# A change to a kernel

A Trainium2 kernel in raw Bass. Each change is traced through the code before it is run; then its result is given, and at the end why.

## The inputs

From the reference program:

~~~python
kernel_name = 'mk_gps_d1_gnn_r8_17e58e'
~~~

The reference program's inputs, by name, type and shape:

~~~text
x: float32 [1250, 512]
src: int32 [21250]
dst: int32 [21250]
edge_weight: float32 [21250]
L0_gnn_Wm: float32 [512, 256]
L0_gnn_bm: float32 [256]
L0_gnn_W1: float32 [512, 128]
L0_gnn_b1: float32 [128]
L0_gnn_gamma: float32 [128]
L0_gnn_beta: float32 [128]
L0_gnn_W2: float32 [128, 512]
L0_gnn_b2: float32 [512]
L0_mix_Wq: float32 [512, 512]
L0_mix_bq: float32 [512]
L0_mix_Wk: float32 [512, 512]
L0_mix_bk: float32 [512]
L0_mix_Wv: float32 [512, 512]
L0_mix_bv: float32 [512]
L0_mix_Wp: float32 [512, 512]
L0_mix_bp: float32 [512]
L0_ffn_Ws: float32 [512, 8]
L0_ffn_bs: float32 [8]
L0_ffn_W1: float32 [8, 512, 256]
L0_ffn_b1: float32 [8, 256]
L0_ffn_W2: float32 [8, 256, 512]
L0_ffn_b2: float32 [8, 512]
~~~

## The kernel

This version passes the check below. Parts that the changes do not touch are left out, as marked.

~~~python
from contextlib import ExitStack
import numpy as np
import concourse.bass as bass
import concourse.mybir as mybir
F32 = mybir.dt.float32
I32 = mybir.dt.int32
I16 = mybir.dt.int16
F16 = mybir.dt.float16
BF16 = mybir.dt.bfloat16
F32R = mybir.dt.float32r
ALU = mybir.AluOpType
ACT = mybir.ActivationFunctionType
X = mybir.AxisListType.X
N, D, NE = 1250, 512, 21250
TP, NT = 125, 10
KD = D // 128
H, DH = 8, 64
MD, GH = D // 2, D // 4
E, F = 8, 256
KF = F // 128
EC = NE // TP
CH = 128
# ... lines 23 to 31 left out
NB = NT * NW
# ... lines 33 to 35 left out
NCH = (NE + NB * (CH - 1)) // CH + 1
SLOTS = NCH * CH
RW = 2
# ... lines 39 to 41 left out
RS, VT, VD = 6, 5, 3
# ... lines 43 to 45 left out
WT = 3
PB, DB = 4, 4
# ... lines 48 to 56 left out
DT = 6
CONSTS, CW = {}, 0
for _n, _w in (("ident", 128), ("ones", 128), ("cols", WIN), ("buck", NB), ("chunks", 2), ("trash", 1),
# ... lines 60 to 63 left out
for _n, _w in (("before", 128), ("buck", 2 * NB), ("cols", WIN), ("ones", 128)):
# ... lines 65 to 72 left out
for _n, _w in (("gamma", 1), ("beta", 1), ("g1", 1), ("b1", KF * E), ("ws", KD * E), ("w2g", D)):
# ... lines 74 to 82 left out
PAIRS = NCH // 2
# ... lines 84 to 86 left out
def build(nc, x, edge_src, edge_dst, edge_w, consts, halves, biases, small, fold, wqkv, wp, bvt, w1f, w2f, b2f, out):
    with ExitStack() as ctx:
# ... lines 89 to 92 left out
        slots = nc.dram_tensor("slots", [SLOTS, RW], F32).ap()
# ... lines 94 to 100 left out
        bv_col = sb("bv_col", [128, KD])
# ... lines 102 to 106 left out
            a, w = HALVES[name]
            return hlf[:, a:a + w]
        def bias(name):
            a, w = BIAS[name]
            return bia[0:TP, a:a + w]
        def little(name):
            a, w = SMALL[name]
            return sml[:, a:a + w]
        ident, ones = const("ident"), const("ones")
        before, zero_col = half("before"), half("before")[:, 0:1]
        base = (nc.sbuf_usable_end - 4 * REGION) // 32 * 32
        def place(name, col, shape, dt=F32):
            return nc.alloc_sbuf_tensor_at(name, shape, dt, offset=base + 4 * col)
        w_raw = place("w_raw", 0, [128, KD, WN])
        w_hi = place("w_hi", 6144, [128, KD, WP], F32R)
# ... lines 122 to 128 stand in the diff
        fld = place("fld", 29656, [128, FW])
        wp_raw = place("wp_raw", 32216, [128, KD, D])
        wp_hi = place("wp_hi", 34264, [128, KD, D], F32R)
        wp_lo = place("wp_lo", 36312, [128, KD, D], F32R)
        qT = place("qT", 0, [128, KD, N])
        ao = k_sb
        E0 = 34264
        hot = place("hot", E0, [TP, NL, NB, LC], F16)
        record = place("record", E0 + 4504, [TP, EC, RW])
        record_b = record[:, :, :].bitcast(BF16)
        s_hi = place("s_hi", E0 + 4848, [TP, EC], I32)
        slot_i = place("slot_i", E0 + 5024, [TP, EC], I32)
        row_i = place("row_i", E0 + 5200, [TP, EC], I32)
        lot_tmp = place("lot_tmp", E0 + 5376, [TP, LC])
        bucket = place("bucket", E0 + 5400, [TP, NL * LC], F16)
# ... lines 144 to 150 left out
        at_2 = place("at_2", E0 + 5496, [TP, 2, PCOLS], BF16)
        sort_v = place("sort_v", E0 + 5560, [TP, VD + 1, PCOLS], BF16)
        sort_r = place("sort_r", E0 + 5664, [TP, PCOLS])
        sort_f = place("sort_f", E0 + 5720, [TP, VT - VD, PCOLS])
        upto = place("upto", E0 + 6672, [128, NB])
        level = place("level", E0 + 6728, [TP, NB])
        zeros = place("zeros", E0 + 6784, [128, 72])
        adj = place("adj", 0, [TP, NB * AW + SPARE * BW2])
        adjw = adj[:, 0:NB * AW].rearrange("p (t w n) -> p t w n", t=NT, w=NW)
        adjT_hi = place("adjT_hi", 13560, [TP, NT, N], F32R)
        adjT_lo = [place(f"adjT_lo{w}", c, [TP, NT, WIN], F32R) for w, c in enumerate((32216, 0, 2512, 5024, 7536))]
        out_hi = place("out_hi", 34720, [TP, NT, GH], F32R)
        out_lo = place("out_lo", 29656, [TP, NT, MD], F32R)
        col_2 = place("col_2", 14560, [128, WIN, 2], BF16)
# ... lines 165 to 176 stand in the diff
        hidc = place("hidc", 26064, [128, 2, WIN])
        hido = place("hido", 40664, [128, 2, WIN])
        comb = place("comb", 36008, [TP, 2, 2, GH])
        hid = place("hid", 26568, [TP, 2, 2, GH])
        hidT = place("hidT", 27080, [128, 2, WIN])
        upd = place("upd", 27584, [TP, 2, D])
        x2T = place("x2T", 28608, [128, 2, KD, TP])
        w1_sb = [place("w1a", 36568, [128, KD // 2, E * F]), place("w1b", 20480, [128, KD // 2, E * F])]
        w2_hi = place("w2_hi", 0, [128, KF, E * D], F32R)
        w2_raw = place("w2_raw", 8192, [128, KF, E * D])
        w2_lo = place("w2_lo", 8192, [128, KF, E * D], F32R)
        b2_sb = place("b2_sb", 16384, [128, E * D])
        row_hot = place("row_hot", 25136, [TP, NT, CH], F16)
        chunk_tag = place("chunk_tag", 25776, [TP, NT, NC], F16)
# ... lines 191 to 212 left out
        hmax = sb("hmax", [TP, 2, H])
        hsum = sb("hsum", [TP, 2, H])
        hrec = sb("hrec", [TP, 2, H])
        ctxd = sb("ctxd", [128, 4, 130])
# ... lines 217 to 226 left out
        ws_sum = sb("ws_sum", [TP, E])
# ... lines 228 to 230 left out
        lmax = sb("lmax", [TP, NT])
        psm = sb("psm", [TP, NT])
        cnt_i = sb("cnt_i", [TP, 2, E], I32)
        cnt = sb("cnt", [TP, 4, E])
        ends = sb("ends", [TP, E + 1])
        pos_i = sb("pos_i", [TP, NT], I32)
        ownf = sb("ownf", [1, NC])
        own_i = sb("own_i", [1, NC], I32)
        posf = sb("posf", [TP, 2, NT])
        rc_i = sb("rc_i", [TP, 2, NT], I32)
        row_2 = sb("row_2", [TP, NT, 2], F16)
        idf = sb("idf", [128, NC])
        out_i = sb("out_i", [128, NC], I32)
        get_i = sb("get_i", [128, NC], I32)
# ... lines 245 to 252 stand in the diff
            return bank[n % 3]
        def hid_at(w):
            return bank[3 + w][:, 0:WIN]
        def hid_to(w):
            return bank[3 + w][:, 256:256 + WIN]
        def upd_at(t):
            return bank[2 + t % 2][0:TP, :]
        def x2_at(t):
            return bank[4 + t % 2]
        def piece(a, i):
            half = E * D // 2
            return a[:, i // 2, i % 2 * half:(i % 2 + 1) * half]
        w1g = fld[:, FOLD["w1g"][0]:FOLD["w1g"][0] + KD * GH].rearrange("p (a k n) -> p a k n", a=2, k=2)
        wmt = fld[:, 0:2 * D].rearrange("p (k n) -> p k n", k=2)
        bm_col = fld[:, FOLD["bm"][0]:FOLD["bm"][0] + 2]
        ld_const, ld_half, ld_edge, ld_w, ld_bias, ld_small, ld_fold = (
            sem("ld_const"), sem("ld_half"), sem("ld_edge"), sem("ld_w"), sem("ld_bias"), sem("ld_small"),
            sem("ld_fold"))
        ld_x = [sem("ld_x0"), sem("ld_x1")]
        ld_wp, ld_w1, ld_b2, ld_bias2 = sem("ld_wp"), sem("ld_w1"), sem("ld_b2"), sem("ld_bias2")
# ... lines 273 to 285 left out
        w_hi_ok, w_lo_ok, xT_lo_ok, wp_hi_ok, wp_lo_ok, aoT_lo_ok = (
            sem("w_hi_ok"), sem("w_lo_ok"), sem("xT_lo_ok"), sem("wp_hi_ok"), sem("wp_lo_ok"), sem("aoT_lo_ok"))
# ... lines 288 to 290 left out
        q_got, k_got, v_ok, m_ok = sem("q_got"), sem("k_got"), sem("v_ok"), sem("m_ok")
# ... lines 292 to 294 left out
        row_ps, row_ok = sem("row_ps"), sem("row_ok")
# ... lines 296 to 298 left out
        key_ok, sort_hot, sort_ps, table_ok, part_ok, rest_ok, col_ok, one_ok, batch_ok, chunk_ps, win_ok = (
            sem("key_ok"), sem("sort_hot"), sem("sort_ps"), sem("table_ok"), sem("part_ok"), sem("rest_ok"),
# ... lines 301 to 311 left out
            sem("log_ok"), sem("lexp_ok"), sem("route_ok"), sem("route_ps"))
        fac_ok, fac_st, id_ok, exp_of = (
            sem("fac_ok"), sem("fac_st"), sem("id_ok"), sem("exp_of"))
        w2_hi_ok, w2_lo_ok, hT_hi_ok, hT_lo_ok = (
            sem("w2_hi_ok"), sem("w2_lo_ok"), sem("hT_hi_ok"), sem("hT_lo_ok"))
        xs_ok, xsT_ps, xsT_ok, h_ps, h_ok, hc_ps, gelu_ok, y_ps, y_ok, o_ok = (
            sem("xs_ok"), sem("xsT_ps"), sem("xsT_ok"), sem("h_ps"), sem("h_ok"), sem("hc_ps"), sem("gelu_ok"),
            sem("y_ps"), sem("y_ok"), sem("o_ok"))
        v_step = sem("v_step")
        def split(eng, dst, srcs, s):
            for a, b in ((0, 112), (112, TP)):
                eng.dma_start(dst(a, b), srcs(a, b)).then_inc(s, 16)
        def batch_of(pair):
            n = next(i for i, (a, b) in enumerate(BATCHES) if a <= pair < b)
# ... lines 326 to 336 stand in the diff
            def edges(v):
                return v.rearrange("(p c) -> p c", p=TP)
            split(sp, lambda a, b: src_i[a:b], lambda a, b: edges(edge_src)[a:b], ld_edge)
            split(sp, lambda a, b: dst_i[a:b], lambda a, b: edges(edge_dst)[a:b], ld_edge)
            split(sp, lambda a, b: wraw[a:b], lambda a, b: edges(edge_w)[a:b], ld_w)
            sp.dma_start(hlf[:, :], halves).then_inc(ld_half, 16)
            sp.dma_start(cst[:, :], consts).then_inc(ld_const, 16)
            sp.wait_ge(zeros_set, 1)
            slots_v = slots.rearrange("(p a n) k -> p a (n k)", p=128, a=6)
            sp.dma_start(slots_v, zeros[:, :].unsqueeze(1).to_broadcast([128, 6, 72])).then_inc(slot_zero, 16)
            xv = x.rearrange("(t p) d -> p t d", p=TP)
            for h in range(2):
                t0 = 5 * h
                split(sp, lambda a, b: rec[a:b, t0:t0 + 5, :], lambda a, b: xv[a:b, t0:t0 + 5, :], ld_x[h])
# ... lines 351 to 356 left out
            sp.dma_start(wp_raw[:, :, :], wp).then_inc(ld_wp, 16)
            sp.dma_start(bv_col[:, :], bvt).then_inc(ld_wp, 16)
            sp.dma_start(bia[:, BIAS1:BIAS2], biases[BIAS1:BIAS2].partition_broadcast(128)).then_inc(ld_bias2, 16)
            sp.dma_start(sml[:, :], small).then_inc(ld_small, 16)
            sp.wait_ge(mix_ps, NT)
            sp.wait_ge(slot_st, 16 * P0)
            sp.dma_start(got[:, :, :], slots.rearrange("(p c) k -> p c k", p=128)).then_inc(ld_got, 16)
# ... lines 364 to 411 left out
        def _(pe):
# ... lines 413 to 424 left out
            pe.matmul(bank[4][0:TP, 0:1], ones[0:1, 0:TP], top[0:1, 2:3], start=True, stop=True).then_inc(top_row, 1)
            pe.wait_ge(count_ok, 1)
            pe.matmul(bank[3][0:TP, 256:256 + NB], ident[:, TP:TP + 1].to_broadcast([128, TP]), upto[:, :],
# ... lines 428 to 430 left out
            for k in range(2):
                mm = pe.matmul(bank[4][0:TP, 0:MD].rearrange("p (a n) -> p a n", a=2),
                               bm_col[:, k:k + 1].to_broadcast([128, TP]), w1g[:, :, k, :],
                               start=(k == 0), stop=(k == 1))
            mm.then_inc(fold_ps, 1)
            def fold_turn(m):
                for k in range(2):
                    mm = pe.matmul(bank[(5, 7)[m // 2]][:, m % 2 * MD:(m % 2 + 1) * MD].rearrange("p (a n) -> p a n", a=2),
                                   wmt[:, k, m * 128:(m + 1) * 128], w1g[:, :, k, :],
                                   start=(k == 0 and m % 2 == 0), stop=(k == 1), skip_group_check=True)
# ... lines 441 to 452 left out
            def split_product(dst, parts):
                n = 3 * len(parts)
                for i, (ab, cd) in enumerate([(u, v) for (ah, al), (bh, bl) in parts
# ... lines 456 to 458 left out
            def project(t):
                pe.wait_ge(xT_ok, t + 1)
                pe.wait_ge(xT_lo_ok, t + 1)
                for b, a, n, free, done in ((3, 0, D, q_got, q_ps), (4, D, D, k_got, k_ps),
                                            (5, 2 * D, D, v_ok, v_ps), (6, 3 * D, MD, m_ok, m_ps)):
                    if t >= 1:
                        pe.wait_ge(free, t)
                    elif b < 6:
                        pe.wait_ge(w_hi_ok, b - 2)
                        pe.wait_ge(w_lo_ok, b - 2)
# ... lines 469 to 471 left out
                        pe.wait_ge(fold_ok, 3)
                    split_product(bank[b][0:TP, 0:n],
                                  [((xT_hi[:, t % 2, k, :], xT_lo[:, t % 2, k, :]),
                                    (w_hi[:, k, a:a + n], w_lo[:, k, a:a + n])) for k in range(KD)]).then_inc(done, 1)
                    if t == 0 and b == 3:
                        fold_turn(3)
                        x_turn(1)
            def context(t):
                r = t % 2
                pe.wait_ge(soft_ok, t + 1)
                pe.wait_ge(v_ok, t + 1)
                if t >= 1:
                    pe.wait_ge(qT_ok, t)
                for k in range(KD):
# ... lines 486 to 496 stand in the diff
            for t in range(NT):
                if 1 <= t < NT - 1:
                    x_turn(t + 1)
# ... lines 500 to 517 stand in the diff
            pe.wait_ge(ctx_ok, 2)
            pe.wait_ge(qT_ok, NT)
            def attend(t):
                if t >= 2:
                    pe.wait_ge(num_used, t - 1)
                for k in range(KD):
                    mm = pe.matmul(num_at(t, k // 2)[:, k % 2, :], qT[:, k, t * TP:(t + 1) * TP],
                                   ctxd[:, k, :], start=True, stop=True)
                mm.then_inc(num_ps, 1)
            def ao_turn(t):
# ... lines 528 to 535 stand in the diff
                    mm = pe.transpose(bank[5 + t % 2][:, k * TP:(k + 1) * TP], ao[:, t % 2, k * 128:(k + 1) * 128],
                                      ident[0:TP, 0:TP])
                mm.then_inc(aoT_ps, 1)
            def mix_out(t):
                pe.wait_ge(aoT_ok, t + 1)
                if t >= 2:
                    pe.wait_ge(mix_ok, t - 1)
                pe.wait_ge(aoT_lo_ok, t + 1)
                if t == 0:
                    pe.wait_ge(wp_hi_ok, 1)
                    pe.wait_ge(wp_lo_ok, KD)
                split_product(bank[t % 2][0:TP, :],
                              [((xT_hi[:, t % 2, k, :], xT_lo[:, t % 2, k, :]),
# ... lines 549 to 556 stand in the diff
                    attend(t + 2)
                if t + 1 < NT:
                    ao_turn(t + 1)
# ... lines 560 to 566 stand in the diff
                pe.wait_ge(sort_hot, n + 1)
                pe.wait_ge(sort_act, n + 1)
                for j in range(2):
                    for v in range(VT):
                        to = bank[1][:, v * NCH:(v + 1) * NCH] if v < 2 else bank[0][:, 0:NCH]
                        mm = pe.matmul(to, row_1h[:, n % RS, v, :, j], chunk_1h[:, n % RS, :, j],
                                       start=(n == 0 and j == 0 and v in (0, 2)),
                                       stop=(n == PCOLS // 2 - 1 and j == 1 and v in (0, 1, VT - 1)), skip_group_check=True)
                mm.then_inc(sort_ps, 1)
# ... lines 576 to 581 stand in the diff
                h = 0 if c + BATCH <= TP else 1
                n = min(BATCH, NCH - c)
                pe.load(in_at[0:n], at_i[h:h + 1, c - h * HALF:c - h * HALF + n])
            def read_new(p):
                n = min(HB, PAIRS - p)
                pe.load(new_at[0:n], at_i[2:3, p:p + n])
            read_new(0)
            for p in range(PAIRS):
                if p % HB == 0:
                    read_in(2 * p)
                if p % HB == HB // 2:
                    read_new(p)
                at_new = pe.snap(new_at[p if p < HB // 2 else (p - HB // 2) % HB], min_val=512 * WB0 + RESET_AT,
                                 max_val=512 * IDLE_IN + RESET_AT)
                if p >= 3:
                    pe.wait_ge(win_ok, p - 2)
                pe.matmul(flat_banks[:, bass.ds(at_new, 1)], before, zero_col, start=True, stop=False,
                          skip_group_check=True)
# ... lines 600 to 604 left out
                for j in range(2):
                    at_in = pe.snap(in_at[(2 * p + j) % BATCH], min_val=512 * WB0, max_val=512 * (WB0 + WBANKS - 1) + AW)
                    for i in range(WT):
                        mm = pe.matmul(flat_banks[:, bass.ds(at_in, AW)], s_hot[:, n % DB, i, q, :, j],
                                       d_hot[:, n % DB, q, :, j], start=False, stop=(i == WT - 1), skip_group_check=True)
                mm.then_inc(chunk_ps, 1)
            def adj_turn(t, part_):
                n = 3 * t + part_
                lo, hi = (0, 4, 8)[part_], (4, 8, 10)[part_]
                if n >= 3:
                    pe.wait_ge(turn_v, n - 2)
                for j in range(lo, hi):
                    mm = pe.transpose(turn_at(n)[0:TP, (j - lo) * TP:(j - lo + 1) * TP],
                                      adjw[:, t, j // 2, j % 2 * TP:(j % 2 + 1) * TP], ident[0:TP, 0:TP])
                mm.then_inc(turn_ps, 1)
            def inward(t):
                for w in range(NW):
                    mm = pe.matmul(hid_at(w), msg[:, t, GH:MD], adjw[:, t, w, 0:WIN], start=(t == 0),
                                   stop=(t == NT - 1), skip_group_check=True)
# ... lines 624 to 629 stand in the diff
                    adj_turn(t, part_)
                if t % 2 == 0:
                    pe.wait_ge(in_ok, t // 2 + 1)
                inward(t)
            ws = little("ws").rearrange("p (k e) -> p k e", k=KD)
            def outward(w, half_):
                if w >= 1 and half_ == 0:
                    pe.wait_ge(hidi_ok, w)
                for j in range(5 * half_, 5 * half_ + 5):
                    cols = slice(w * WIN, (w + 1) * WIN)
                    pe.matmul(hid_to(w), out_hi[:, j, :], adjT_hi[:, j, cols], start=False, stop=False, skip_group_check=True)
                    pe.matmul(hid_to(w), out_hi[:, j, :], adjT_lo[w][:, j, :], start=False, stop=False, skip_group_check=True)
                    mm = pe.matmul(hid_to(w), out_lo[:, j, 0:GH], adjT_hi[:, j, cols], start=False,
                                   stop=(j == NT - 1), skip_group_check=True)
                if half_ == 1:
# ... lines 645 to 660 left out
            def hid_out(t):
# ... lines 662 to 664 left out
                pe.matmul(upd_at(t), hidT[:, t // 2 % 2, t % 2 * TP:(t % 2 + 1) * TP], little("w2g"),
# ... lines 666 to 674 left out
            def route(t):
                pe.wait_ge(x2T_ok, t + 1)
                for k in range(KD):
                    mm = pe.matmul(bank[6][0:TP, t * E:(t + 1) * E], x2T[:, t % 2, k, :], ws[:, k, :],
                                   start=(k == 0), stop=(k == KD - 1), skip_group_check=True)
                mm.then_inc(log_ps, 1)
            pe.wait_ge(ld_small, 16)
# ... lines 682 to 711 left out
            for t in range(NT):
                n = NT - t
                mm = pe.matmul(bank[7][0:TP, (t + 1) * E:(NT + 1) * E].rearrange("p (a e) -> p a e", a=n),
                               half("ones")[0:TP, 0:TP], oh16[:, t:t + 1, :].to_broadcast([TP, n, E]), start=(t == 0),
                               stop=False, skip_group_check=True)
            mm = pe.matmul(bank[7][0:TP, 0:NT * E], half("before")[0:TP, 0:TP], oh16[:, :, :].rearrange("p t e -> p (t e)"),
                           start=False, stop=True, skip_group_check=True)
# ... lines 719 to 773 left out
        def _(dve):
            steps = [0]
            def own_step(ins):
                ins.then_inc(v_step, 1)
                steps[0] += 1
                dve.wait_ge(v_step, steps[0])
# ... lines 780 to 790 left out
            for i, b in enumerate(MARKED):
                a = MARKED[i - 1] if i else 0
                for n in range(a, b):
                    shape = [TP, NB, LC // 2, 2]
                    last = dve.tensor_tensor(hot[:, n, :, :].rearrange("p b (c j) -> p b c j", j=2),
                                             bucket[:, n * LC:n * LC + LC].rearrange("p (c j) -> p c j", j=2).unsqueeze(1)
                                             .to_broadcast(shape),
                                             half("buck")[0:TP, :].rearrange("p (b j) -> p b j", j=2).unsqueeze(2)
                                             .to_broadcast(shape), ALU.is_equal)
                last.then_inc(hot_ok, 1)
# ... lines 801 to 842 left out
            def finish_lot(i):
# ... lines 844 to 847 left out
                dve.scalar_tensor_tensor(row_i[:, a:b], slot_i[:, a:b], float(NCH), lot_tmp[:, 0:b - a], ALU.mult,
# ... lines 849 to 866 left out
            for t in range(DT):
                last = norm_stats(t)
            own_step(last)
            def chunk_tables():
# ... lines 871 to 875 left out
                ends = prs[:, 1:2, :].to_broadcast([TP, 2, NB])
                chunks = const("chunks")[0:TP, :].unsqueeze(2).to_broadcast([TP, 2, NB])
                pair = const("chunks")[0:TP, 0:1].to_broadcast([TP, NB])
# ... lines 879 to 884 left out
                dve.tensor_copy(of_c[0:1, 3, 0:1], ones[0:1, 0:1])
# ... lines 886 to 905 left out
            def low_part(i):
                dve.wait_ge(w_hi_ok, i + 1)
                a = i * D
                dve.tensor_tensor(w_lo[:, :, a:a + D], w_raw[:, :, a:a + D], w_hi[:, :, a:a + D],
                                  ALU.subtract).then_inc(w_lo_ok, 1)
            dve.wait_ge(fold_ps, 1)
            dve.tensor_copy(bias("m"), bank[4][0:TP, 0:MD]).then_inc(fold_ok, 1)
            dve.wait_ge(std_ok, 1)
            own_step(dve.reciprocal(rstd[:, :], std[:, :]))
            dve.scalar_tensor_tensor(nmr[:, :], mv[:, :, 0], -1.0, rstd[:, :], ALU.mult, ALU.mult).then_inc(rstd_ok, 1)
            low_part(0)
            def xT_split(t):
                dve.wait_ge(xT_ok, t + 1)
                dve.tensor_tensor(xT_lo[:, t % 2, :, :], bank[0][:, 0:KD * TP].rearrange("p (k n) -> p k n", k=KD),
                                  xT_hi[:, t % 2, :, :], ALU.subtract).then_inc(xT_lo_ok, 1)
            xT_split(0)
            low_part(1)
            low_part(2)
            for i in range(2):
# ... lines 925 to 931 stand in the diff
                if t >= 2:
                    dve.wait_ge(ctx_ps, t - 1)
                heads = [a.rearrange("p (h d) -> p h d", d=DH) for a in (q_sb[:, t, :], k_sb[:, r, :])]
                def top_of(i, b, a, ps, got_):
                    dve.wait_ge(ps, t + 1)
                    dve.tensor_tensor(a, bank[3 + i][0:TP, :], bias(b), ALU.add).then_inc(got_, 1)
                    dve.wait_ge(got_, t + 1)
                    dve.tensor_reduce(hmax[:, i, :], heads[i], X, ALU.max, negate=True).then_inc(top_ok, 1)
                top_of(0, "q", q_sb[:, t, :], q_ps, q_got)
                top_of(1, "k", k_sb[:, r, :], k_ps, k_got)
                if t + 1 < NT:
                    xT_split(t + 1)
                if t == 1:
                    own_step(dve.memset(ctxd[:, :, :], 0.0))
# ... lines 946 to 953 left out
                    finish_lot(t)
                else:
                    sort_values()
                dve.wait_ge(m_ps, t + 1)
                dve.tensor_tensor(msg[:, t, :], bank[6][0:TP, 0:MD], bias("m"), ALU.add).then_inc(m_ok, 1)
                dve.wait_ge(exp_ok, 2 * t + 2)
                own_step(dve.reciprocal(hrec[:, :, :], hsum[:, :, :]))
                for i in range(2):
                    last = dve.tensor_tensor(heads[i], heads[i], hrec[:, i, :].unsqueeze(2).to_broadcast([TP, H, DH]),
                                             ALU.mult)
                last.then_inc(soft_ok, 1)
            dve.wait_ge(wp_hi_ok, 1)
            for k in range(KD):
                dve.tensor_tensor(wp_lo[:, k, :], wp_raw[:, k, :], wp_hi[:, k, :], ALU.subtract).then_inc(wp_lo_ok, 1)
# ... lines 968 to 974 stand in the diff
                dve.tensor_tensor(xT_lo[:, t % 2, :, :], bank[5 + t % 2][:, 0:KD * TP].rearrange("p (k n) -> p k n", k=KD),
                                  xT_hi[:, t % 2, :, :], ALU.subtract).then_inc(aoT_lo_ok, 1)
            def attend(t):
                dve.wait_ge(num_ps, t + 1)
                if t >= 2:
                    dve.wait_ge(aoT_ps, t - 1)
                for hf in range(2):
                    last = dve.reciprocal(rden[:, hf, :, :], num_at(t, hf)[:, :, 128:130])
                own_step(last)
                for hf in range(2):
                    last = dve.tensor_tensor(
                        ao[:, t % 2, hf * 256:(hf + 1) * 256].rearrange("p (k h d) -> p k h d", k=2, h=2),
                        num_at(t, hf)[:, :, 0:128].rearrange("p k (h d) -> p k h d", h=2),
                        rden[:, hf, :, :].unsqueeze(3).to_broadcast([TP, 2, 2, DH]), ALU.mult)
                last.then_inc(num_used, 1)
# ... lines 990 to 994 left out
            def of_pair(a, n, w):
                return a[:, 2 * n:2 * n + 2].unsqueeze(1).to_broadcast([TP, w, 2])
            def sort_places(n):
                if n == 0:
                    dve.wait_ge(m_ps, NT)
                    dve.wait_ge(col_ok, 1)
                if n >= 2:
                    dve.wait_ge(sort_hot, n - 1)
                    dve.wait_ge(sort_act, n - 1)
                dve.tensor_tensor(row_one[:, n % 2, :, :], col_2[0:TP, 0:CH, :], of_pair(at_2[:, 0, :], n, CH),
                                  ALU.is_equal).then_inc(sort_one, 1)
                if n >= RS:
                    dve.wait_ge(sort_ps, n - RS + 1)
                dve.tensor_tensor(chunk_1h[:, n % RS, :, :], col_2[0:TP, 0:NCH, :], of_pair(at_2[:, 1, :], n, NCH), ALU.is_equal)
            def sort_parts(n):
                shape = [TP, VD, CH, 2]
                dve.wait_ge(sort_one, n + 1)
                dve.tensor_tensor(row_1h[:, n % RS, 0:VD, :, :], row_one[:, n % 2, :, :].unsqueeze(1).to_broadcast(shape),
# ... lines 1013 to 1022 stand in the diff
                        sort_places(t // 2)
                    else:
                        sort_parts(t // 2 - 1)
                if t >= 2:
                    mix_add(t - 2)
            aoT_split(NT - 1)
            sort_parts(4)
            dve.wait_ge(num_ps, NT)
            dve.wait_ge(m_ps, NT)
            mix_add(NT - 2)
            sort_places(5)
            sort_parts(5)
            mix_add(NT - 1)
            for n in range(EARLY, PCOLS // 2):
# ... lines 1037 to 1041 left out
            for k in range(2):
                dve.tensor_tensor(parts[:, k, :], got_b[:, :, k], bank[1][:, k * NCH:(k + 1) * NCH], ALU.add)
            dve.tensor_tensor(table[:, :], got[:, :, 1], bank[0][:, 0:NCH], ALU.add).then_inc(table_ok, 1)
            dve.wait_ge(table_ok, 1)
            dve.wait_ge(col_ok, 1)
            for n, (p0, p1) in enumerate(BATCHES):
                k, r = p1 - p0, n % DB
                def values(i):
                    return parts[:, i, 2 * p0:2 * p1].rearrange("p (a j) -> p a j", j=2).unsqueeze(2)
# ... lines 1051 to 1054 left out
                dve.tensor_tensor(s_one[:, n % 2, 0:k, :, :], col_2[:, 0:CH, :].unsqueeze(1).to_broadcast([128, k, CH, 2]),
                                  values(0).to_broadcast([128, k, CH, 2]), ALU.is_equal).then_inc(one_ok, 1)
                if n == 0:
                    dve.wait_ge(part_ok, 1)
                    dve.tensor_tensor(rest[:, :], table[:, :], parts[:, 2, :], ALU.subtract).then_inc(rest_ok, 1)
                if n >= DB:
                    dve.wait_ge(chunk_ps, BATCHES[n - DB][1])
                dve.tensor_tensor(d_hot[:, r, 0:k, 0:WIN, :], col_2[:, :, :].unsqueeze(1).to_broadcast([128, k, WIN, 2]),
                                  values(1).to_broadcast([128, k, WIN, 2]), ALU.is_equal)
                if n == 0:
                    dve.wait_ge(part_ok, 2)
                    dve.wait_ge(rest_ok, 1)
                    own_step(dve.tensor_tensor(parts[:, 4, :], rest[:, :], parts[:, 3, :], ALU.subtract))
                dve.wait_ge(one_ok, n + 1)
                for i in range(WT):
                    m = k - 1 if i == WT - 1 and k == PB and n >= 1 else k
                    last = dve.tensor_tensor(s_hot[:, r, i, 0:m, :, :], s_one[:, n % 2, 0:m, :, :],
                                             values(2 + i)[:, 0:m, :, :].to_broadcast([128, m, CH, 2]), ALU.mult)
# ... lines 1073 to 1078 stand in the diff
            dve.reciprocal(rinv[:, :], rse[:, :]).then_inc(rinv_ok, 1)
            dve.tensor_scalar(valid[:, :], rs[:, :], 0.0, None, ALU.is_gt)
            dve.wait_ge(rinv_ok, 1)
            def turn_copy(n):
                t, part_ = n // 3, n % 3
                lo, hi = (0, 4, 8)[part_], (4, 8, 10)[part_]
                dve.wait_ge(turn_a, n + 1)
                dve.tensor_tensor(adjT_lo[t // 2][:, lo:hi, t % 2 * TP:(t % 2 + 1) * TP],
                                  turn_at(n)[0:TP, 0:(hi - lo) * TP].rearrange("p (j n) -> p j n", j=hi - lo),
                                  adjT_hi[:, lo:hi, t * TP:(t + 1) * TP], ALU.subtract).then_inc(turn_v, 1)
            def scale_in(t):
                a = msg[:, t:t + 2, GH:MD]
                dve.tensor_tensor(a, a, rinv[:, t:t + 2].unsqueeze(2).to_broadcast([TP, 2, GH]), ALU.mult).then_inc(in_ok, 1)
            scale_in(0)
            dve.wait_ge(mix_ok, NT)
            dve.wait_ge(row_ok, 1)
            for t in range(NT):
# ... lines 1096 to 1102 left out
                last = dve.tensor_tensor(rec[:, t, :], rec[:, t, :], bias("p"), ALU.add)
            own_step(last)
            def hid_var(w):
                dve.wait_ge(hn_ps, w + 1)
                for i in range(2):
                    t = 2 * w + i
                    last = dve.tensor_scalar(comb[:, w % 2, i, :], bank[0][0:TP, (2 + i) * GH:(3 + i) * GH], rinv[:, t:t + 1], None,
                                             ALU.mult)
                own_step(last)
# ... lines 1112 to 1114 left out
                for i in range(2):
                    last = dve.bn_stats(stat[:, 2 * w + i, :], comb[:, w % 2, i, :])
                own_step(last)
                for i in range(2):
                    last = dve.bn_aggr(mv[:, 2 * w + i, :], stat[:, 2 * w + i, :])
                last.then_inc(hvar_ok, 1)
            def hid_norm(w):
# ... lines 1122 to 1125 left out
                for i in range(2):
                    t = 2 * w + i
                    last = dve.tensor_scalar(hid[:, w % 2, i, :], comb[:, w % 2, i, :], mv[:, t, 0:1],
                                             rstd[:, t:t + 1], ALU.subtract, ALU.mult)
                last.then_inc(hn_ok, 1)
            def upd_bias(t):
# ... lines 1132 to 1134 left out
                dve.tensor_tensor(upd[:, t % 2, :], upd_at(t), bias("g2"), ALU.add).then_inc(upd_ok, 1)
# ... lines 1136 to 1163 left out
            def over_e(a):
                return a.unsqueeze(2).to_broadcast([TP, NT, E])
            own_step(dve.tensor_tensor(shift[:, :, :], over_e(factors[:, :, 2]),
                                       ws_sum[:, :].unsqueeze(1).to_broadcast([TP, NT, E]), ALU.mult))
            own_step(dve.tensor_tensor(shift[:, :, :], shift[:, :, :],
                                       bias("s").unsqueeze(1).to_broadcast([TP, NT, E]), ALU.add))
# ... lines 1170 to 1192 left out
            own_step(dve.scalar_tensor_tensor(eq[:, :, :], ends[:, 0:E].unsqueeze(1).to_broadcast([TP, NT, E]), float(CH),
# ... lines 1194 to 1200 left out
            own_step(dve.tensor_copy(row_2[:, :, :], rc_i[:, 0, :].unsqueeze(2).to_broadcast([TP, NT, 2])))
            shape = [TP, NT, CH // 2, 2]
            dve.tensor_tensor(row_hot[:, :, :].rearrange("p t (c j) -> p t c j", j=2),
                              half("cols")[0:TP, 0:CH].rearrange("p (c j) -> p c j", j=2).unsqueeze(1).to_broadcast(shape),
                              row_2[:, :, :].unsqueeze(2).to_broadcast(shape), ALU.is_equal)
            own_step(dve.tensor_tensor(chunk_hot[:, :, :], const("cols")[0:TP, 0:NC].unsqueeze(1).to_broadcast([TP, NT, NC]),
                                       posf[:, 1, :].unsqueeze(2).to_broadcast([TP, NT, NC]), ALU.is_equal))
            dve.tensor_tensor(chunk_tag[:, :, :], chunk_hot[:, :, :],
                              const("tag")[0:TP, :].unsqueeze(2).to_broadcast([TP, NT, NC]), ALU.mult).then_inc(route_ok, 1)
            own_step(dve.tensor_tensor(own[:, :, :], ends[0:1, 1:E + 1].unsqueeze(1).to_broadcast([1, NC, E]),
# ... lines 1211 to 1248 left out
        def _(act):
            act.wait_ge(ld_w, 32)
            act.wait_ge(top_sb, 1)
            act.activation(record[:, :, 1], wraw[:, :], ACT.Exp, bias=top[:, 3:4]).then_inc(w_exp, 1)
            act.activation(std[:, 0:1], const("eps")[0:TP, :], ACT.Sqrt).then_inc(sum_ok, 1)
            act.wait_ge(ld_x[1], 32)
            for t in range(DT, NT):
                last = act.activation(q_sb[:, t, :], rec[:, t, 0:D], ACT.Copy, accum_out=x_sum[:, 0, t - DT:t - DT + 1])
            last.then_inc(sum_ok, 1)
# ... lines 1258 to 1261 left out
            for t in range(DT, NT):
                last = act.activation(q_sb[:, t - DT, :], rec[:, t, 0:D], ACT.Square, bias=x_sum[:, 1, t - DT:t - DT + 1],
                                      accum_out=x_sum[:, 2, t - DT:t - DT + 1])
            last.then_inc(sum_ok, 1)
# ... lines 1266 to 1273 left out
            act.activation(std[:, :], mv[:, :, 1], ACT.Sqrt, bias=const("eps")[0:TP, :]).then_inc(std_ok, 1)
            act.wait_ge(rstd_ok, 1)
            def norm(t):
                if t >= 2:
                    act.wait_ge(xT_ps, t - 1)
                act.activation(xn[:, t % 2, :], rec[:, t, 0:D], ACT.Identity, bias=nmr[:, t:t + 1],
# ... lines 1280 to 1287 left out
            def q_copy(t):
                act.wait_ge(qT_ps, t + 1)
                if t == 0:
                    act.wait_ge(w_lo_ok, 3)
# ... lines 1292 to 1301 left out
            for t in range(NT):
                if t + 1 < NT:
                    x_copy(t + 1)
                for i, a in enumerate((q_sb[:, t, :], k_sb[:, t % 2, :])):
                    act.wait_ge(top_ok, 2 * t + i + 1)
                    for h in range(H):
                        ah = a[:, h * DH:(h + 1) * DH]
                        last = act.activation(ah, ah, ACT.Exp, bias=hmax[:, i, h:h + 1], accum_out=hsum[:, i, h:h + 1])
                    last.then_inc(exp_ok, 1)
                    if i == 0 and t + 2 < NT:
                        norm(t + 2)
                if t == NT - 2:
                    act.wait_ge(ld_wp, 32)
                    act.wait_ge(pick_ok, 5)
                    act.activation(wp_hi[:, :, :], wp_raw[:, :, :], ACT.Copy).then_inc(wp_hi_ok, 1)
# ... lines 1317 to 1323 stand in the diff
            q_copy(NT - 1)
            act.wait_ge(ctx_ps, NT)
            act.wait_ge(ctxd_zero, 1)
            ctx_copies(lambda dst, src: act.activation(dst, src, ACT.Copy), 1).then_inc(ctx_ok, 1)
            act.wait_ge(m_ps, NT)
            act.activation(col_2[:, :, :], half("cols").unsqueeze(2).to_broadcast([128, WIN, 2]), ACT.Copy).then_inc(col_ok, 1)
            def act_parts(n):
                act.wait_ge(sort_one, n + 1)
                if n >= RS:
                    act.wait_ge(sort_ps, n - RS + 1)
                for j in range(2):
                    for v in range(VD, VT):
                        last = act.activation(row_1h[:, n % RS, v, :, j], row_one[:, n % 2, :, j], ACT.Copy,
                                              scale=sort_f[:, v - VD, 2 * n + j:2 * n + j + 1])
                last.then_inc(sort_act, 1)
# ... lines 1339 to 1350 left out
            act.wait_ge(table_ok, 1)
            act.activation(parts[:, 2, :], table[:, :], ACT.Copy).then_inc(part_ok, 1)
            act.wait_ge(rest_ok, 1)
            act.activation(parts[:, 3, :], rest[:, :], ACT.Copy).then_inc(part_ok, 1)
# ... lines 1355 to 1360 left out
            def low_hot(n):
# ... lines 1362 to 1365 left out
                for j in range(2):
                    last = act.activation(s_hot[:, n % DB, WT - 1, PB - 1, :, j], s_one[:, n % 2, PB - 1, :, j], ACT.Copy,
                                          scale=low_f[:, c + j:c + j + 1])
                last.then_inc(act_hot, 1)
# ... lines 1370 to 1398 left out
            def hid_in(w):
                if w >= 2:
                    act.wait_ge(hn_ps, w - 1)
                return act.activation(hidc[:, w % 2, :], hid_at(w), ACT.Identity, bias=little("g1"))
# ... lines 1403 to 1409 left out
            def hid_std(w):
                act.wait_ge(hvar_ok, w + 1)
                act.activation(std[:, 2 * w:2 * w + 2], mv[:, 2 * w:2 * w + 2, 1], ACT.Sqrt,
                               bias=const("eps")[0:TP, :]).then_inc(hstd_ok, 1)
            def hid_relu(w):
# ... lines 1415 to 1417 left out
                act.activation(hidT[:, w % 2, :], bank[1][:, 0:WIN], ACT.Relu, bias=little("beta"),
                               scale=little("gamma")).then_inc(hidT_ok, 1)
# ... lines 1420 to 1431 left out
            act.wait_ge(ld_small, 16)
# ... lines 1433 to 1461 left out
            act.activation(std[:, :], mv[:, :, 1], ACT.Sqrt, bias=const("eps")[0:TP, :]).then_inc(std2_ok, 1)
            act.wait_ge(log_ok, 1)
            act.activation(logit[:, :, :], logit[:, :, :], ACT.Exp).then_inc(lexp_ok, 1)
            def xs_norm(c):
# ... lines 1466 to 1468 left out
                act.activation(xs[:, c % 2, :], rec_c[:, c % RING, 0:D], ACT.Identity, bias=rec_c[:, c % RING, R_NM:R_NM + 1],
# ... lines 1470 to 1476 left out
            def gelu(c):
# ... lines 1478 to 1481 left out
                for f in range(KF):
                    b1 = little("b1").rearrange("p (f e) -> p f e", f=KF)
                    act.activation(hT[:, c % 2, f, :], bank[2][:, f * CH:(f + 1) * CH], ACT.Gelu,
                                   bias=b1[:, f, bass.ds(e, 1)]).then_inc(gelu_ok, 1)
# ... lines 1486 to 1502 left out
def constants():
# ... lines 1504 to 1509 left out
    put("ones", 1.0)
# ... lines 1511 to 1519 left out
def half_constants():
# ... lines 1521 to 1525 left out
    put("ones", 1.0)
# ... lines 1527 to 1563 left out
~~~

## The check

Each version is built for the chip and then run in the instruction-level simulator with its race detector on. The run must end, and the outputs must be finite and agree with the reference within bounds. A version can fail by a data race, a semaphore race, a deadlock, NaN or inf, wrong values, a read of memory that it has not written, or a refusal by the build. The simulator fills memory that was never written with NaN and refuses most reads of bytes that still belong to an earlier tile.

## Change 1, to the kernel above

~~~diff
--- before.py
+++ after.py
@@ -122,7 +122,7 @@
         w_lo = place("w_lo", 13312, [128, KD, WP], F32R)
         q_sb = place("q_sb", 20480, [TP, NT, D])
         k_sb = place("k_sb", 25600, [TP, 2, D])
-        v_sb = place("v_sb", 26624, [TP, 2, KD, 129])
+        v_sb = place("v_sb", 5000, [TP, 2, H, DH + 1])
         xT_hi = place("xT_hi", 27656, [128, 2, KD, TP], F32R)
         xT_lo = place("xT_lo", 28656, [128, 2, KD, TP], F32R)
         msg = place("msg", 29656, [TP, NT, MD])
@@ -165,12 +165,12 @@
         chunk_1h = place("chunk_1h", 14816, [TP, RS, NCH, 2], BF16)
         row_one = place("row_one", 16112, [TP, 2, CH, 2], BF16)
         row_1h = place("row_1h", 16368, [TP, RS, VT, CH, 2], BF16)
-        got = place("got", 32216, [128, NCH, RW])
+        got = place("got", 27256, [128, NCH, RW])
         got_b = got[:, :, :].bitcast(BF16)
-        table = place("table", 32648, [128, NCH])
-        rest = place("rest", 33512, [128, NCH])
-        parts = place("parts", 33728, [128, 2 + WT, NCH], BF16)
-        low_f = place("low_f", 34272, [128, NCH])
+        table = place("table", 27688, [128, NCH])
+        rest = place("rest", 27904, [128, NCH])
+        parts = place("parts", 28120, [128, 2 + WT, NCH], BF16)
+        low_f = place("low_f", 28664, [128, NCH])
         d_hot = place("d_hot", 16064, [128, DB, PB, AW, 2], BF16)
         s_one = place("s_one", 20088, [128, 2, PB, CH, 2], BF16)
         s_hot = place("s_hot", 21112, [128, DB, WT, PB, CH, 2], BF16)
@@ -245,8 +245,9 @@
         banks = ctx.enter_context(nc.psum_tensor("banks", [128, 8, 512], F32))
         bank = [banks[:, i, :] for i in range(8)]
         flat_banks = banks[:, :, :].rearrange("p b n -> p (b n)")
-        def ctx_at(k):
-            return bank[7][:, k * 129:(k + 1) * 129] if k < 3 else bank[2][:, 0:129]
+        def ctx_at(h):
+            s = 64 * (h % 2)
+            return bank[7][s:s + 64, h // 2 * (DH + 1):(h // 2 + 1) * (DH + 1)]
         def num_at(t, half):
             return bank[((3, 2), (4, 7))[t % 2][half]][0:TP, 0:260].rearrange("p (k n) -> p k n", k=2)
         def turn_at(n):
@@ -326,11 +327,9 @@
             return n, pair - BATCHES[n][0]
         def ctx_copies(copy, h):
             s = slice(64 * h, 64 * h + 64)
-            got = bank[7][s, 0:387].rearrange("p (k n) -> p k n", k=3)
-            copy(ctxd[s, 0:3, s], got[:, :, s])
-            copy(ctxd[s, 0:3, 128 + h], got[:, :, 128])
-            copy(ctxd[s, 3, s], bank[2][s, s])
-            return copy(ctxd[s, 3, 128 + h:129 + h], bank[2][s, 128:129])
+            got = bank[7][s, 0:KD * (DH + 1)].rearrange("p (k n) -> p k n", k=KD)
+            copy(ctxd[s, :, s], got[:, :, 0:DH])
+            return copy(ctxd[s, :, 128 + h], got[:, :, DH])
         block = ctx.enter_context(nc.Block())
         @block.sync
         def _(sp):
@@ -486,11 +485,9 @@
                     mm = pe.transpose(bank[1][:, k * TP:(k + 1) * TP], q_sb[:, t, k * 128:(k + 1) * 128],
                                       ident[0:TP, 0:TP])
                 mm.then_inc(qT_ps, 1)
-                for k in range(KD):
-                    kk = k_sb[:, r, k * 128:(k + 1) * 128]
-                    first, last = t == 0 and k == 0, t == NT - 1
-                    mm = pe.matmul(ctx_at(k), kk, v_sb[:, r, k, :], start=first or (t == 0 and k == 3), stop=last,
-                                   skip_group_check=True)
+                for h in range(H):
+                    mm = pe.matmul(ctx_at(h), k_sb[:, r, h * DH:(h + 1) * DH], v_sb[:, r, h, :],
+                                   start=(t == 0 and h < 2), stop=(t == NT - 1), skip_group_check=True)
                 mm.then_inc(ctx_ps, 1)
             x_turn(0)
             fold_turn(2)
@@ -500,18 +497,7 @@
                 project(t)
                 if t >= 1:
                     context(t - 1)
-            pe.wait_ge(ld_wp, 32)
-            pe.wait_ge(m_ok, NT)
-            def bias_row(k):
-                return pe.matmul(bank[6][0:TP, :], bv_col[:, k:k + 1].to_broadcast([128, TP]), wp_raw[:, k, :],
-                                 start=(k == 0), stop=(k == KD - 1))
-            bias_row(0)
-            bias_row(1)
             context(NT - 1)
-            pe.wait_ge(ld_small, 16)
-            for k in range(KD):
-                pe.matmul(bank[5][0:TP, 256:256 + E], ones[:, 0:TP], little("ws")[:, k * E:(k + 1) * E], start=(k == 0),
-                          stop=(k == KD - 1), skip_group_check=True)
             pe.wait_ge(own_ok, 1)
             pe.transpose(bank[5][0:8, 0:TP], of_c[:, 0:4, :].rearrange("p a i -> p (a i)"), ident[0:TP, 0:TP]
                          ).then_inc(own_ps, 1)
@@ -528,8 +514,6 @@
                 pe.wait_ge(ao_ok, t + 1)
                 if t == 0:
                     pe.wait_ge(at_ok, 1)
-                if t == 1:
-                    pe.wait_ge(row_ok, 1)
                 if t >= 2:
                     pe.wait_ge(aoT_lo_ok, t - 1)
                 for k in range(KD):
@@ -549,8 +533,6 @@
                                 (wp_hi[:, k, :], wp_lo[:, k, :])) for k in range(KD)]).then_inc(mix_ps, 1)
             attend(0)
             attend(1)
-            bias_row(2)
-            bias_row(3).then_inc(row_ps, 1)
             ao_turn(0)
             for t in range(NT):
                 if t + 2 < NT:
@@ -560,7 +542,6 @@
                 mix_out(t)
             pe.wait_ge(num_used, NT)
             pe.wait_ge(aoT_lo_ok, NT)
-            pe.wait_ge(row_ok, 1)
             pe.wait_ge(mix_ok, NT)
             pe.wait_ge(col_ok, 1)
             for n in range(PCOLS // 2):
@@ -576,6 +557,16 @@
             pe.wait_ge(slot_st, 16 * P0)
             for _ in range(RUN_UP):
                 pe.matmul(bank[IDLE_IN][:, 0:WIN], ident, const("cols"), start=True, stop=True)
+            pe.wait_ge(table_ok, 1)
+            pe.wait_ge(ld_wp, 32)
+            for k in range(KD):
+                pe.matmul(bank[0][0:TP, :], bv_col[:, k:k + 1].to_broadcast([128, TP]), wp_raw[:, k, :], start=(k == 0),
+                          stop=(k == KD - 1))
+            pe.wait_ge(ld_small, 16)
+            for k in range(KD):
+                mm = pe.matmul(bank[1][0:TP, 0:E], ones[:, 0:TP], little("ws")[:, k * E:(k + 1) * E], start=(k == 0),
+                               stop=(k == KD - 1))
+            mm.then_inc(row_ps, 1)
             in_at = [pe.alloc_register(f"in_at{i}") for i in range(BATCH)]
             new_at = [pe.alloc_register(f"new_at{i}") for i in range(HB)]
             def read_in(c):
@@ -624,6 +615,7 @@
                 if t == NT - 1:
                     mm.then_inc(in_ps, 1)
             pe.wait_ge(mix_ok, NT)
+            pe.wait_ge(row_ok, 1)
             pe.wait_ge(win_ok, PAIRS)
             for t in range(NT):
                 for part_ in range(3):
@@ -925,7 +917,8 @@
                 dve.wait_ge(fold_hi, i + 1)
                 dve.tensor_tensor(w_lo[:, 2 * i:2 * i + 2, WN:WP], bank[(5, 7)[i]][:, :].rearrange("p (k n) -> p k n", k=2),
                                   w_hi[:, 2 * i:2 * i + 2, WN:WP], ALU.subtract).then_inc(fold_ok, 1)
-            own_step(dve.memset(v_sb[:, :, :, 128:129], 1.0))
+            dve.wait_ge(w_lo_ok, 3)
+            own_step(dve.memset(v_sb[:, :, :, DH:DH + 1], 1.0))
             dve.wait_ge(ld_bias, 16)
             for t in range(NT):
                 r = t % 2
@@ -968,7 +961,6 @@
             dve.wait_ge(ctx_ps, NT)
             ctx_copies(dve.tensor_copy, 0).then_inc(ctx_ok, 1)
             dve.wait_ge(own_ps, 1)
-            dve.tensor_copy(ws_sum[:, :], bank[5][0:TP, 256:256 + E])
             dve.tensor_copy(at_i[:, 0:TP], bank[5][0:8, 0:TP]).then_inc(at_ok, 1)
             def aoT_split(t):
                 dve.wait_ge(aoT_ok, t + 1)
@@ -1013,10 +1005,6 @@
                                   sort_v[:, 0:VD, 2 * n:2 * n + 2].unsqueeze(2).to_broadcast(shape), ALU.mult).then_inc(sort_hot, 1)
             for t in range(NT):
                 attend(t)
-                if t == 0:
-                    dve.wait_ge(row_ps, 1)
-                    dve.wait_ge(ld_bias2, 16)
-                    dve.tensor_tensor(bias("p"), bias("p"), bank[6][0:TP, :], ALU.add).then_inc(row_ok, 1)
                 if t >= 1:
                     aoT_split(t - 1)
                     if t % 2 == 1:
@@ -1073,6 +1061,10 @@
                 last.then_inc(batch_ok, 1)
                 if n == 0:
                     dve.tensor_tensor(low_f[:, :], rest[:, :], parts[:, 3, :], ALU.subtract).then_inc(low_ok, 1)
+            dve.wait_ge(row_ps, 1)
+            dve.wait_ge(ld_bias2, 16)
+            dve.tensor_copy(ws_sum[:, :], bank[1][0:TP, 0:E])
+            dve.tensor_tensor(bias("p"), bias("p"), bank[0][0:TP, :], ALU.add).then_inc(row_ok, 1)
             dve.wait_ge(win_ok, PAIRS)
             own_step(dve.tensor_reduce(rs[:, :], adjw[:, :, :, WIN], X, ALU.add))
             own_step(dve.tensor_scalar(rse[:, :], rs[:, :], 1e-6, None, ALU.add))
@@ -1317,7 +1309,7 @@
                 act.wait_ge(v_ps, t + 1)
                 if t >= 2:
                     act.wait_ge(ctx_ps, t - 1)
-                act.activation(v_sb[:, t % 2, :, 0:128], bank[5][0:TP, :].rearrange("p (k n) -> p k n", k=KD),
+                act.activation(v_sb[:, t % 2, :, 0:DH], bank[5][0:TP, :].rearrange("p (h n) -> p h n", h=H),
                                ACT.Copy).then_inc(v_ok, 1)
                 if t >= 1:
                     q_copy(t - 1)
~~~

### Trace

1. The diff, in order.
- v_sb moves from column 26624 to 5000, shape [TP, 2, 8, 65].
- got, table, rest, parts, low_f move from 32216 and up to 27256..28880.
- ctx_at takes a head: bank 7 only, 64-partition halves, 65 columns per head pair.
- ctx_copies loses the bank 2 copies.
- context runs 8 matmuls per tile.
- bias_row (bank 6) and the ws product (bank 5, columns 256 up) leave the early PE code, with the waits ld_wp, m_ok, ld_small, row_ok.
- They return after RUN_UP, in banks 0 and 1, behind table_ok; row_ok is waited before the adj turns.
- DVE's w_lo_ok wait precedes the ones memset; its ws_sum copy and bias add move behind the batches.
- ACT writes v_sb per head.

2. v_sb extent. 2 * 8 * 65 = 1040 columns, 5000..6040. qT is KD * N = 5000 columns at 0, so it ends where v_sb begins. w_hi at 6144 is beyond. w_raw runs from 0 up to that point, so v_sb lies in the tail of w_raw. Could v_sb be written while w_raw is still read? w_raw's readers are the w_hi conversions and low_part(0..2). low_part(i) waits `w_hi_ok, i + 1`, so the third w_lo_ok follows all three conversions and differences. The memset now sits behind `dve.wait_ge(w_lo_ok, 3)`, and DVE itself issues those three increments earlier, so that wait cannot hang. ACT writes v_sb after `act.wait_ge(v_ps, t + 1)`; at t = 0 PE waited w_hi_ok and w_lo_ok to 3 for b = 5 before producing v_ps. Both writers are ordered.

3. Are all 65 columns written before PE reads them? Memset writes column 64 of every head in both slots, completed by own_step before any DVE soft_ok. ACT writes `v_sb[:, t % 2, :, 0:DH]` from a PSUM view of [TP, 8, 64] = 512 columns. context waits soft_ok and v_ok at t + 1. Reuse: at t = 2 ACT waits `ctx_ps, 1`, so slot 0 has been read. The ones column is never overwritten, because ACT stops at DH.

4. Next tenant of 5000..6040: adj at 0, filled from the window banks. Those need chunk matmuls, which PE issues after context(9); matmuls complete in program order. ordered through chunk_ps.

5. Matmul legality. Head 1: stationary k_sb[125, 64], moving v_sb[125, 65], output at partitions 64..127, columns 0..64. The Trainium skill (TensorE page) allows an output start of 0/32/64/96 and takes the column tile from it. Head 7 writes columns 195..259 of partitions 64..127, inside the bank.

6. Accumulation bits. At t = 0 h = 0 starts: clears bank 7 on quadrants 0 and 1. h = 1 starts: clears quadrants 2 and 3, leaving h = 0 alone, since the skill's PSUM page makes the zero region bank × written quadrants. h = 2 has start False on quadrants 0/1, new columns 65..129: bits clear, overwrite. h = 3 likewise. At t = 1 all bits are set, all add; t = 9 the same. Was bank 7 free at t = 0? fold_turn used it; project(0) waits `fold_ok, 3` before context(0) is issued.

7. The values. For h = 2k + parity, rows s hold head h's key features, columns 0..63 its value features, column 64 the key sum. ctx_copies puts `got[:, :, 0:DH]` into ctxd[s, :, s] and `got[:, :, DH]` into 128 + h: the diagonal blocks and sums that the old 129-wide product gave. DVE reads partitions 0..63 and ACT 64..127, different quadrants of the bank. Both precede `pe.wait_ge(ctx_ok, 2)`, after which attend(1) reuses bank 7.

8. Removed `m_ok, NT`. ao_turn(1) writes bank 6, which DVE read for msg. What still orders them? The msg add for t = 9 precedes the soft_ok increment for t = 9 in DVE's strict FIFO, and context(9) waits soft_ok 10. That closes it. Removed row_ok in ao_turn guarded bank 6 against the bias reader, which no longer uses it. Removed ld_wp: wp_hi waits `ld_wp, 32` on ACT, and mix_out waits wp_hi_ok.

9. The moved tables. NCH: NB = 50, (21250 + 6350) // 128 + 1 = 216. got 432 columns: 27256..27688; table to 27904; rest to 28120; parts 5 * 216 / 2 = 540 to 28660; low_f 28664..28880. s_hot is 4*3*4*128*2 bf16 = 6144 columns from 21112, ending exactly at 27256. So new neighbours do not touch it. The overlap is xT_hi (27656..28656) and xT_lo (28656 up). Last use of both is mix_out(9): its split_product reads them, and DVE's aoT_split precedes it via aoT_lo_ok. The got DMA waits `sp.wait_ge(mix_ps, NT)`, so it lands after. DVE's uses of table and parts consume got; the wait on ld_got is in the omitted lines.

10. Later printed tenants: hidT 27080..27580, upd 27584..28608, x2T from 28608. They come after the window stage; DVE's batches consumed parts, and ACT's low_hot consumed low_f before act_hot and the final chunks. `dve.wait_ge(win_ok, PAIRS)` stands between.

11. wp_raw now lives longer (32216..34264). Printed tenants of those columns: adjT_lo[0] at 32216, written by turn_copy, after DVE's own `row_ps` wait in queue order. The old got/table/parts have left. out_hi starts at 34720. wp_raw is safe among the printed placements.

12. New PE block. It waits `table_ok, 1`, whose DVE instruction comes after the additions reading bank 1 and itself reads bank 0; so both are free when PE starts them. ld_small and wp loads are issued on SP before its mix_ps wait. Deadlock? table_ok needs sort_ps and got, both earlier than this block; the first three batches need no chunk_ps; DVE waits row_ps only after all batches, and PE issues row_ps before its first chunk. No cycle.

13. Do the windows overwrite banks 0 and 1 before DVE reads them at the end of the batches? WB0 and WBANKS stand in omitted lines. IDLE_IN is neither 0 nor 1 sensibly, since RUN_UP writes it while table is being read. The printed lines do not decide WB0, and no printed line shows a clash; this stays the residual risk. The turn banks `bank[n % 3]` are guarded by the new `pe.wait_ge(row_ok, 1)`, met after both DVE reads.

14. Consumers: bias("p") is added into rec behind `mix_ok, NT` and `row_ok, 1`, on DVE after the new write. ws_sum is read far later in shift. The add waits `ld_bias2, 16`. mix_add's body is not printed; with row_ok formerly raised at t = 0 and waited again before the late rec add, the late add is the printed use.

15. Weighing: every new access has an ordering wait. The riskiest is banks 0 and 1 held across the chunk loop, with table_ok before and row_ok before the turns; next is v_sb in w_raw, closed by `dve.wait_ge(w_lo_ok, 3)`. The forecast is that the version will pass.

Verdict before the run: it passes the check (chance of passing: 83 in 100).

### Result

The version passed the check. It also gave the right result on a Trainium2 chip.

## Why change 1 passed

A near version failed with a data race:

~~~text
RaceCondition: Single-core race (core 0)
WRITE(v_sb_54) without proper synchronization with prior op READ(w_raw_49) which is DVE instruction #61, but this WRITE is only synchronized with DVE instructions through #60.
Prior Instruction I-6755 : DVE TensorTensor wait:S[w_hi_ok]>=2 out=[dt.float32r@w_lo_51_set+512:[[7168, 128], [1792, 4], [1, 512]]] in=[dt.float32@w_raw_49_set+512:[[6144, 128], [1536, 4], [1, 512]], dt.float32r@w_hi_50_set+512:[[7168, 128], [1792, 4], [1, 512]]] op=AluOpType.subtract  update:S[w_lo_ok]++1
Current Instruction I-6762 : DVE Memset out=[dt.float32@v_sb_54_set+64:[[1040, 125], [65, 16]]] mode=Const constant=1065353216  update:S[v_step]++1
~~~

From that version to this one:

~~~diff
--- before.py
+++ after.py
@@ -918,4 +918,5 @@
                 dve.tensor_tensor(w_lo[:, 2 * i:2 * i + 2, WN:WP], bank[(5, 7)[i]][:, :].rearrange("p (k n) -> p k n", k=2),
                                   w_hi[:, 2 * i:2 * i + 2, WN:WP], ALU.subtract).then_inc(fold_ok, 1)
+            dve.wait_ge(w_lo_ok, 3)
             own_step(dve.memset(v_sb[:, :, :, DH:DH + 1], 1.0))
             dve.wait_ge(ld_bias, 16)
~~~

The easiest place to break was the new v_sb at column 5000. It holds 2 * 8 * 65 = 1040 columns, 5000..6040, inside w_raw (4 * 1536 = 6144 columns from 0, row lengths from the message). In w_raw's k = 3 row, which starts at 4608, that is offsets 392..1432, so it crosses all three 512-wide slices that low_part reads. The ones memset therefore overwrites bytes that low_part(0), (1) and (2) read.

`dve.wait_ge(w_lo_ok, 3)` closes this, because each low_part increments w_lo_ok once. ACT's data write is held by v_ps: PE waits `w_lo_ok, b - 2` = 3 for b = 5 before that product.

The near version lacks only that wait. Its message names WRITE(v_sb_54), the memset I-6762, against READ(w_raw_49), I-6755, which waits w_hi_ok >= 2 and so is low_part(1). The memset was synchronized only through DVE #60, one short of #61.

The deciding rule comes from the message: a later write on the same engine still needs synchronization with the earlier read. Whether the chip would corrupt w_lo without the wait is not run; the skill's measured stale cases are reads after writes.

The trace in hindsight. Step 2 decided it: it found v_sb inside w_raw and closed both the memset and the ACT write with the right lines; the memset against a low_part read of w_raw is the pair the near version's message reports, and the ACT write is not in it. The recount agrees: v_sb ends at 6040, NCH is 216, low_f ends at 28880, s_hot ends at 27256, xT_hi spans 27656..28656. Step 13 rested on left-out WB0 and WBANKS and on a guess about IDLE_IN; step 4 on the unprinted adj writer, and step 9 on the unprinted ld_got wait. The pass settles these three doubts for the simulator, and the correct chip run adds to it. No second fault was named.

To carry over. When an SBUF buffer is moved into bytes that an earlier tensor still occupies, list every reader and writer of those bytes, including those on the writing engine itself, and find a wait or an explicit drain that covers each of them before the first write, a small constant memset included.
